# A change to a kernel

A Trainium2 kernel in raw Bass. Each change is traced through the code before it is run; then its result is given, and at the end why.

## The inputs

From the reference program:

~~~python
kernel_name = 'mk_gnn_preln_d4_gnn_r8_98f856'
~~~

The reference program's inputs, by name, type and shape:

~~~text
x: float32 [6250, 256]
src: int32 [100000]
dst: int32 [100000]
edge_type_11: int32 [100000]
L0_gnn_W_l: float32 [256, 256]
L0_gnn_W_r: float32 [256, 256]
L0_gnn_att: float32 [4, 64]
L0_gnn_bias: float32 [256]
L0_gnn_W1: float32 [256, 256]
L0_gnn_b1: float32 [256]
L0_gnn_W2: float32 [256, 256]
L0_gnn_b2: float32 [256]
L0_gnn_gamma1: float32 [256]
L0_gnn_beta1: float32 [256]
L0_gnn_gamma2: float32 [256]
L0_gnn_beta2: float32 [256]
L1_gnn_weight: float32 [256, 256]
L1_gnn_bias: float32 [256]
L1_gnn_alpha: float32 [11, 1]
L2_gnn_W1_msg: float32 [256, 256]
L2_gnn_b1_msg: float32 [256]
L2_gnn_W1_self: float32 [256, 256]
L2_gnn_b1_self: float32 [256]
L2_gnn_W2_msg: float32 [256, 256]
L2_gnn_b2_msg: float32 [256]
L2_gnn_W2_self: float32 [256, 256]
L2_gnn_b2_self: float32 [256]
L3_gnn_W_u: float32 [8, 256]
L3_gnn_b_u: float32 [8]
L3_gnn_W_v: float32 [8, 256]
~~~

## The kernel

This version passes the check below. Parts that the changes do not touch are left out, as marked.

~~~python
from contextlib import ExitStack
import numpy as np
import concourse.bass as bass
from concourse import mybir
F32 = mybir.dt.float32
I32 = mybir.dt.int32
BF16 = mybir.dt.bfloat16
ALU = mybir.AluOpType
ACT = mybir.ActivationFunctionType
AX = mybir.AxisListType
P = 128
N, D, E = (6250, 256, 100000)
NT = -(-N // P)
NP = NT * P
# ... lines 15 to 17 left out
PAIRS = ET // 2
NV = PAIRS + NT - 1
S = 2 * NV
SB = -(-S // P)
SP_ = SB * P
VP = SP_ // 2
VG = 4
NU = NV // VG
# ... lines 26 to 32 stand in the diff
RELS = 11
LN_EPS = BN_EPS = 1e-05
BIG = 1e+30
GT = 7
# ... lines 37 to 40 left out
class Count:
    def __init__(self, sem):
        self.sem, self.base = (sem, 0)
class U:
    def __init__(self, val, c):
        self.val, self.c = (val, c)
class Turn:
    def __init__(self, val, c, total, inside):
        self.val, self.c, self.total, self.inside = val, c, total, inside
    def has(self, lag):
        return self.inside or 0 <= self.c - lag < self.total
    def at(self, lag):
        return U(self.val - lag, self.c - lag)
def turns(eng, total, body, lag, steady=None, written_out=False):
# ... lines 55 to 70 left out
def build(nc, t, out):
    with ExitStack() as top:
        made = {}
        def own(name):
            made[name] = made.get(name, 0) + 1
            return name if made[name] == 1 else f'{name}_{made[name]}'
        def sb(name, shape, dt=F32, ctx=top):
            return ctx.enter_context(nc.sbuf_tensor(own(name), shape, dt))
        def bank(name, ctx):
            return ctx.enter_context(nc.psum_tensor(own(name), [P, 512], F32))
# ... lines 81 to 87 stand in the diff
        def part(region, at, shape):
            n = int(np.prod(shape))
            v = region[:, at:at + n]
            if len(shape) == 2:
                v = v.rearrange('p (a b) -> p a b', b=shape[1])
            elif len(shape) == 3:
                v = v.rearrange('p (a b c) -> p a b c', b=shape[1], c=shape[2])
            return v
        A256, B256, C256 = (tiles(A, D), tiles(B, D), tiles(C, D))
        ident = sb('ident', [P, P])
        iota = sb('iota', [P, P])
        gidx = sb('gidx', [P, ET], I32)
        rel = sb('rel', [P, S])
# ... lines 101 to 106 stand in the diff
        nmr = sb('nmr', [P, NT])
        deg = sb('deg', [P, NT])
# ... lines 109 to 111 left out
        def dram(name, shape, dt=F32):
            return nc.dram_tensor(name, shape, dt).ap()
        T0, T1, T2, T3 = (dram(f'table{i}', [NP, D]) for i in range(4))
# ... lines 115 to 119 left out
        et_d = dram('edge_tile_of_step', [P, SB])
        wgt_d = dram('weights_by_step', [P, S])
# ... lines 122 to 133 stand in the diff
        tr_full = [sem(f's_tr_full{b}') for b in (0, 1)]
        lhs_full = [sem(f's_lhs_full{b}') for b in (0, 1)]
        mid_full = [sem(f's_mid_full{b}') for b in (0, 1)]
# ... lines 137 to 143 stand in the diff
        slot_kept = [sem(f's_slot_kept{b}') for b in range(RING)]
        aux_full = [sem(f's_aux_full{b}') for b in (0, 1)]
        aux_free = [sem(f's_aux_free{b}') for b in (0, 1)]
        ping, pong, stats_done = (sem('s_ping'), sem('s_pong'), sem('s_stats'))
# ... lines 148 to 154 stand in the diff
        def of_visits(eng, table, v0, regs, top):
            eng.load(regs, table[0:1, bass.ds(v0, len(regs))])
            return [eng.snap(r, min_val=0, max_val=top) for r in regs]
        def registers(eng, name, n):
            name = own(f'r_{name}')
            return [eng.alloc_register(f'{name}_{k}') for k in range(n)]
        def at_tile(view, v):
            return view[:, bass.ds(v, 1), :].rearrange('p a c -> p (a c)')
# ... lines 163 to 173 left out
        with ExitStack() as ctx:
            pss = [bank(f'ps_m{i}', ctx) for i in range(2)]
            keys_i = part(A, 0, [ET]).bitcast(I32)
            keys = part(A, 800, [PAIRS])
# ... lines 178 to 197 left out
            with phase() as block:
# ... lines 199 to 249 left out
                def _(v):
# ... lines 251 to 268 left out
                    v.tensor_tensor(keys, keys, lane, ALU.add).then_inc(own_v, 1)
                    v.wait_ge(own_v, 1)
                    v.sem_inc(own_v, -1)
                    v.tensor_scalar(step_i, step_i, 1, None, ALU.logical_shift_right).then_inc(own_v, 1)
# ... lines 273 to 275 left out
                    v.wait_ge(own_v, 1)
# ... lines 277 to 282 stand in the diff
                        v.sem_inc(own_v, -1)
                    v.tensor_tensor(ntf, visit, pair, ALU.subtract)
                    v.tensor_scalar(pair, pair, float(PAIRS - 1), None, ALU.min).then_inc(own_v, 1)
# ... lines 286 to 305 left out
                    for c in range(SB):
# ... lines 307 to 311 left out
                        v.tensor_copy(visits[0:1, 1, c * 64:(c + 1) * 64], pss[1][0:1, 2 * P:3 * P].rearrange('p (k two) -> p k two', two=2)[:, :, 0]).then_inc(own_v, 1)
# ... lines 313 to 315 left out
                    v.tensor_scalar(visits[0:1, 4, :], visits[0:1, 1, :], 2 * RG0 - 1, None, ALU.bitwise_and)
# ... lines 317 to 323 stand in the diff
                    v.tensor_scalar(visits[0:1, 3, :], visits[0:1, 1, :], 1, None, ALU.logical_shift_right).then_inc(own_v, 1)
# ... lines 325 to 327 left out
                    v.wait_ge(hot_full[1], 1)
                    v.sem_inc(hot_full[1], -1)
# ... lines 330 to 367 left out
                def _(te):
# ... lines 369 to 387 left out
                        te.transpose(pss[0][:, 2 * P:3 * P], wrow[:, c, :], ident[:, :]).then_inc(tr_full[0], 1)
# ... lines 389 to 398 stand in the diff
                            v.bn_stats(st[:, bass.ds(u.val, 1), :].rearrange('p a c -> p (a c)'), at_tile(view, u.val))
# ... lines 400 to 431 left out
                    def _(a):
# ... lines 433 to 439 stand in the diff
                mb = sb('mid_bias', [P, 2], F32, ctx) if mid_bias else None
                hs = sb('src_tile', [P, 2, nsrc, D], F32, ctx)
# ... lines 442 to 444 left out
                psO = [bank(f'psO{b}', ctx) for b in (0, 1)]
                psM = [bank(f'psM{b}', ctx) for b in (0, 1)]
# ... lines 447 to 452 stand in the diff
                        sp.sem_inc(aux_full[0], 1)
                        sp.sem_inc(aux_full[1], 1)
                        if save:
                            for g in range(GT):
                                sp.wait_ge(s_add.sem, 2 + (g + 1) * GT + s_add.base)
                                for table, view in save:
                                    sp.dma_start(table[g * GT * P:(g + 1) * GT * P, :].rearrange('(t p) c -> p t c', p=P), view[:, g * GT:(g + 1) * GT, :]).then_inc(s_st.sem, 16)
                                    s_st.base += 16
                            sp.wait_ge(s_st.sem, s_st.base)
# ... lines 462 to 556 left out
                    def _(v):
# ... lines 558 to 579 left out
                        elif self_stages:
# ... lines 581 to 587 left out
                            for t_ in turns(v, NT, 8, 3):
# ... lines 589 to 593 left out
                                    total(t_.at(1))
# ... lines 595 to 601 stand in the diff
                        def _(g):
                            gpsimd(g, rows)
                s_add.base += NT + 2
        def ln_pre(view, keep=None):
            def pre(a, u, hs):
# ... lines 607 to 615 left out
        def segment_softmax(LG, logits, heads, room, peak=None, beside=None, by_step=False):
# ... lines 617 to 628 left out
            with ExitStack() as ctx:
                carry = sb('carry', [P, SB, 3, H], F32, ctx)
                dstrow = sb('dstrow', [P, SB, P], F32, ctx)
                ps = [bank(f'ps_s{b}', ctx) for b in (0, 1)]
# ... lines 633 to 637 left out
                        def _(sp):
                            if h0 == 0:
                                load(sp, dstrow[:, :, :], dst_d.rearrange('p (c e) -> p c e', e=P))
                                if by_step:
                                    load(sp, valid, step_d.rearrange('p (c e) -> p c e', e=P))
                                    load(sp, etcol, et_d, allow_slow_non_contiguous=True)
                                loaded(sp)
                                sp.sem_inc(aux_full[0], 1)
# ... lines 646 to 874 left out
                        def _(a):
                            if beside:
                                beside(a)
                            for h in range(H):
                                a.wait_ge(ping, 1)
                                a.sem_inc(ping, -1)
                                x = a.activation(RL[:, h], RL[:, h], ACT.Exp)
                            x.then_inc(hot_full[0], 1)
# ... lines 883 to 886 left out
        def rows_count(name, n=2):
            return [Count(sem(f's_rows_{name}{b}')) for b in range(n)]
        def add_visits(v, u, regs, acc, ps, width, nbank):
            nt = of_visits(v, node_of, u.val * VG, regs, NT - 1)
            for j in range(VG):
                v.wait_ge(step_full, 1)
                v.sem_inc(step_full, -1)
                v.wait_ge(s_add.sem, u.val * VG + (j + nbank) + s_add.base)
                dst_ = at_tile(acc, nt[j])
                v.tensor_tensor(dst_, dst_, ps[(u.c * VG + j) % nbank][:, 0:width], ALU.add).then_inc(s_add.sem, 1)
        def zero_acc(v, acc_flat, nbank):
            v.memset(acc_flat, 0.0).then_inc(own_v, 1)
            v.wait_ge(own_v, 1)
            v.sem_inc(own_v, -1)
# ... lines 901 to 908 stand in the diff
                if keep:
                    keep(u, b)
# ... lines 911 to 917 stand in the diff
                sp.sem_inc(ring_free[b], 1)
            for b in range(ring):
                sp.sem_inc(ring_free[b], 1)
# ... lines 921 to 928 left out
        def gather(g, table, rows_of, s_rows, ring, per, free, idx):
# ... lines 930 to 934 left out
            def fetch(u):
                at = u.c % ring * wide
                for half in (0, 1):
# ... lines 938 to 940 left out
                    for j in range(per):
                        column = at + half * per + j
                        g.indirect_dma_start(out=rows_of(b * per + j), out_offset=None, in_=table, in_offset=bass.IndirectOffsetOnAxis(ap=idx[:, column:column + 1], axis=0)).then_inc(s_rows[b].sem, 16)
            for t_ in turns(g, steps, ring, 1):
# ... lines 945 to 947 left out
                if t_.has(0):
# ... lines 949 to 963 stand in the diff
                if own:
# ... lines 965 to 970 left out
                def beside(u):
                    return u.c % 2 == 0 and (not isinstance(u.val, int) or u.val // 2 < NT)
                with phase() as block:
                    @block.sync
                    def _(sp):
# ... lines 976 to 980 left out
                        if own:
                            load(sp, W[:, :, :], kchunks(t[own[1]]))
                            load(sp, ownb[:, :], bcast_row(t[own[2]]))
                        if weighted or fold or own:
# ... lines 985 to 991 stand in the diff
                            b = u.c // 2 % 2
                            if beside(u):
                                a.wait_ge(src_free[b], 1)
                                a.sem_inc(src_free[b], -1)
                                a.dma_start(parts[:, b, 0:CHAINS, :], scat.rearrange('(k n) c -> n k c', k=CHAINS)[bass.ds(u.val * (P // 2), P), :, :]).then_inc(s_load[b].sem, 16)
                        def own_fill(u):
                            if beside(u):
                                a.activation(h_tile[:, :], at_tile(own[0], u.val // 2), ACT.Copy).then_inc(mid_full[0], 1)
                        def own_copyT(u):
                            if beside(u):
                                a.wait_ge(tr_full[0], 1)
                                a.sem_inc(tr_full[0], -1)
                                a.activation(hT[:, :, :].rearrange('p k n -> p (k n)'), psH[:, 0:2 * P], ACT.Copy).then_inc(lhs_full[0], 1)
# ... lines 1005 to 1010 left out
                        if fold:
                            for t_ in turns(a, 2 * NT, 4, 0, written_out=True):
# ... lines 1013 to 1034 stand in the diff
                                te.sem_inc(mid_full[0], -1)
                                for k in (0, 1):
                                    x = te.transpose(psH[:, k * P:(k + 1) * P], h_tile[:, k * P:(k + 1) * P], ident[:, :])
                                x.then_inc(tr_full[0], 1)
                        def own_mm(u):
                            if beside(u):
                                te.wait_ge(lhs_full[0], 1)
                                te.sem_inc(lhs_full[0], -1)
                                for k in (0, 1):
                                    x = te.matmul(psW[:, 0:D], hT[:, k, :], W[:, k, :], start=k == 0, stop=k == 1)
                                x.then_inc(res_full[0], 1)
# ... lines 1046 to 1055 stand in the diff
                                te.sem_inc(aux_full[1], -1)
                            for t_ in turns(te, NU, 2, 0, written_out=True):
                                multiply(t_.at(0))
# ... lines 1059 to 1068 stand in the diff
                        if fold:
                            s_add_start(v, NB)
# ... lines 1071 to 1077 stand in the diff
                            else:
                                for j in range(GS):
# ... lines 1080 to 1086 stand in the diff
                                v.sem_inc(res_full[0], -1)
                                v.tensor_tensor(at_tile(own[0], u.val // 2), psW[:, 0:D], ownb[:, :], ALU.add)
# ... lines 1089 to 1093 left out
                        def fold_add(u):
                            if beside(u):
# ... lines 1096 to 1102 stand in the diff
                                v.sem_inc(own_v, -1)
# ... lines 1104 to 1136 stand in the diff
            if fold:
                for b in (0, 1):
                    s_load[b].base += 16 * len(range(b, NT, 2))
        def attention_fetch0(LG, attc, room):
            G = part(room, 0, [RG0 * EG, D])
            rows_by = part(room, RG0 * EG * D, [2, GS * P // 2]).bitcast(BF16)
            spread = part(room, RG0 * EG * D + GS * P, [2, GS * P])
            s_rows = rows_count('att0_', RG0)
            s_keep = [Count(sem(f's_keep{b}')) for b in range(RG0)]
            s_row_in = [sem(f's_row_in{b}') for b in (0, 1)]
            row_free = [sem(f's_row_free{b}') for b in (0, 1)]
            with ExitStack() as ctx:
                idx = sb('gather_rows', [P, 2 * RG0 * EG], I32, ctx)
# ... lines 1150 to 1154 left out
                with phase() as block:
                    @block.sync
                    def _(sp):
                        sp.wait_ge(ping, 1)
                        sp.sem_inc(ping, -1)
                        for h in range(HEADS0):
                            load(sp, attc[h % 2 * 64:h % 2 * 64 + 64, h // 2, h:h + 1], t['L0_gnn_att'][h:h + 1, :].rearrange('a c -> c a'), allow_slow_non_contiguous=True)
                        loaded(sp)
                        sp.sem_inc(pong, 1)
                        def keep(u, b):
# ... lines 1165 to 1171 stand in the diff
                    @block.scalar
                    def _(a):
                        def rows_in(u):
# ... lines 1175 to 1179 left out
                            a.dma_start(rows_by[:, b, :], rrow_d[bass.ds(u.val * 2, GS), :].rearrange('(a q) e -> a (q e)', a=1).partition_broadcast(P).rearrange('p a e -> p (a e)')).then_inc(s_row_in[b], 16)
# ... lines 1181 to 1191 left out
                    def _(te):
                        regs = registers(te, 'nt_att0', VG)
                        def fetch_xr(u):
# ... lines 1195 to 1198 left out
                            nt = te.snap(regs[u.c % VG], min_val=0, max_val=NT - 1)
# ... lines 1200 to 1238 left out
                    def _(v):
# ... lines 1240 to 1251 left out
                        def hots(u):
                            if u.c % VG:
                                return
                            b = u.c // VG % 2
                            v.wait_ge(s_row_in[b], 16)
                            v.sem_inc(s_row_in[b], -16)
                            v.tensor_scalar(spread[:, b, :], rows_by[:, b, :], lane_no[:, 0:1], None, ALU.is_equal).then_inc(hot_ready[b], 1)
# ... lines 1259 to 1261 left out
                        def feats(u):
# ... lines 1263 to 1266 left out
                            slot = v.snap(slots[u.c % VG], min_val=0, max_val=2 * RG0 - 1)
                            group = v.snap(groups[u.c % VG], min_val=0, max_val=NEG)
# ... lines 1269 to 1295 left out
                        for b in (0, 1):
                            v.wait_ge(aux_free[b], 1)
                            v.sem_inc(aux_free[b], -1)
                            v.wait_ge(row_free[b], 1)
# ... lines 1300 to 1314 stand in the diff
                with phase() as block:
                    @block.sync
                    def _(sp):
                        pairs = registers(sp, f'pair_in_{name}', VG)
                        def back(u):
                            b = u.c % LB
                            pair = of_visits(sp, pair_of, u.val * VG, pairs, PAIRS - 1)
                            sp.wait_ge(back_free[b], 1)
# ... lines 1323 to 1350 left out
                    def _(te):
                        def multiply(u):
# ... lines 1353 to 1357 left out
                            for j in range(VG):
# ... lines 1359 to 1365 left out
                                x.then_inc(step_full, 1)
# ... lines 1367 to 1369 left out
                    def _(v):
                        regs = registers(v, f'nt_{name}', VG)
# ... lines 1372 to 1377 stand in the diff
                        for b in (0, 1):
                            v.sem_inc(slot_kept[b], 1)
                        zero_acc(v, acc_flat, NB)
                        def scale(u):
                            b, lb = (u.c % 2, u.c % LB)
                            pair = of_visits(v, pair_of, u.val * VG, pairs, PAIRS - 1)
                            v.wait_ge(s_back_in[lb], 16 * VG)
                            v.sem_inc(s_back_in[lb], -16 * VG)
# ... lines 1386 to 1412 left out
        def grp(view, u, n=GT):
            return view[:, bass.ds(u.val * n, n), :]
        def column_norm(Y, gamma, beta, finish, scale_, gb, beside=None):
# ... lines 1416 to 1423 left out
                    def _(sp):
                        load(sp, gb[:, 0, :], bcast_row(gamma))
                        load(sp, gb[:, 1, :], bcast_row(beta))
                        if beside:
                            beside(sp)
                        sp.wait_ge(s_in.sem, s_in.base)
                        sp.sem_inc(aux_full[0], 1)
                    @block.gpsimd
                    def _(g):
                        g.memset(ones[:, 0, :], 1.0).then_inc(own_p, 1)
                        g.wait_ge(own_p, 1)
                        g.sem_inc(own_p, -1)
                        g.affine_select(out=ones[:, 1, :], in_=ones[:, 0, :], compare_op=ALU.is_ge, fill=0.0, base=TAIL - 1, pattern=[[0, P]], channel_multiplier=-1).then_inc(own_p, 1)
                        g.wait_ge(own_p, 1)
                        g.sem_inc(own_p, -1)
                        g.sem_inc(hot_full[0], 1)
# ... lines 1440 to 1535 left out
        def scatter_pass(SUP, room, table):
            Q = 4
            NQ = S // Q
            RB = 4
# ... lines 1540 to 1553 left out
                earlier = sb('earlier', [P, 2, Q], F32, ctx)
                idx = sb('idx', [P, RB, Q], I32, ctx)
# ... lines 1556 to 1725 left out
        def attention_fetch3(LG, SV, rows_room, T_room):
# ... lines 1727 to 1738 left out
            with ExitStack() as ctx:
                idx = sb('gather_rows', [P, 2 * R3 * GS], I32, ctx)
                psS = [bank(f'psS{b}', ctx) for b in (0, 1)]
                with phase() as block:
# ... lines 1743 to 1767 left out
                    def _(g):
                        gather(g, T4, lambda k: G[:, k, :], s_rows, R3, GS, free3, idx)
                    @block.scalar
                    def _(a):
                        def rows_in(u):
                            b = u.c % 2
                            a.wait_ge(row_free[b], 1)
                            a.sem_inc(row_free[b], -1)
                            a.dma_start(rows_by[:, b, :], rrow_d[bass.ds(u.val * GS, GS), :].rearrange('(a q) e -> a (q e)', a=1).partition_broadcast(P).rearrange('p a e -> p (a e)')).then_inc(s_row_in[b], 16)
                        for t_ in turns(a, NU, 2, 0, written_out=True):
                            rows_in(t_.at(0))
# ... lines 1779 to 1794 left out
                    def _(v):
# ... lines 1796 to 1802 left out
                        def hots(u):
                            b = u.c % 2
                            v.wait_ge(s_row_in[b], 16)
                            v.sem_inc(s_row_in[b], -16)
                            v.tensor_scalar(spread[:, b, :], rows_by[:, b, :], lane_no[:, 0:1], None, ALU.is_equal).then_inc(hot_full[b], 1)
# ... lines 1808 to 1833 left out
                        steady = (NU - first) // R3 * R3
# ... lines 1835 to 1889 left out
        with ExitStack() as L0:
            LG = sb('logits0', [P, SP_, HEADS0], F32, L0)
            attc = sb('att_cols', [P, 2, HEADS0], F32, L0)
# ... lines 1893 to 1901 stand in the diff
                with phase() as block:
                    @block.sync
                    def _(sp):
                        def group(u):
                            sp.wait_ge(src_free[0], 1)
                            sp.sem_inc(src_free[0], -1)
                            sp.dma_start(xl[:, :, :], T0[bass.ds(u.val * (GT * P), GT * P), :].rearrange('(t p) c -> p t c', p=P)).then_inc(s_load[0].sem, 16)
                        for t_ in turns(sp, GT, GT, 0):
                            group(t_.at(0))
                        sp.wait_ge(s_zero.sem, s_zero.base)
# ... lines 1912 to 1923 left out
                    def _(v):
                        v.sem_inc(src_free[0], 1)
# ... lines 1926 to 1931 stand in the diff
                            v.tensor_scalar(x2[:, :, 0:1], hit, -1.0, BIG, ALU.add, ALU.mult).then_inc(own_v, 1)
# ... lines 1933 to 2019 left out
        dense_loop(1, D, w_ffn, copy_pre, post_ffn, mid_bias=True, nrows=1, prepare=(norm_mult, norm_shift))
# ... lines 2021 to 2034 left out
        def post_support(v, u, ps, rows):
# ... lines 2036 to 2043 stand in the diff
                def norm(u):
                    x = a.activation(at_tile(A256, u.val), at_tile(B256, u.val), ACT.Relu, bias=nmr[:, bass.ds(u.val, 1)], scale=rstd[:, bass.ds(u.val, 1)])
                    if u.c % GT == GT - 1:
                        x.then_inc(res_full[0], 1)
                for t_ in turns(a, NT, GT, 0):
                    norm(t_.at(0))
            @block.sync
            def _(sp):
                for g in range(GT):
                    sp.wait_ge(res_full[0], 1)
                    sp.sem_inc(res_full[0], -1)
# ... lines 2055 to 2063 stand in the diff
                load(sp, rows[:, 0, :], bcast_row(t[f'L2_gnn_b{k}_msg']))
# ... lines 2065 to 2076 stand in the diff
            v.scalar_tensor_tensor(out=y, in0=rows[:, 0, :], scalar=dg, in1=y, op0=ALU.mult, op1=ALU.add).then_inc(own_v, 1)
# ... lines 2078 to 2095 stand in the diff
            LG3 = sb('logits3', [P, SP_, HEADS3], F32, L3)
            SV = sb('dst_scores', [P, NT, HEADS3], F32, L3)
# ... lines 2098 to 2104 left out
            def post_uv(v, u, ps, rows):
                v.tensor_tensor(H4[:, bass.ds(u.val, 1), D:WT].rearrange('p a c -> p (a c)'), ps[:, 0:HEADS3], rows[:, 0, 0:HEADS3], ALU.add)
                return v.tensor_copy(at_tile(SV, u.val), ps[:, HEADS3:2 * HEADS3])
            dense_loop(1, 2 * HEADS3, w_uv, pre_uv, post_uv, nrows=1, save=[(T4, H4)])
# ... lines 2109 to 2115 stand in the diff
                    @block.vector
                    def _(v):
                        def final(u):
                            acc = ACC3[:, bass.ds(u.val * GT, GT), :]
                            v.tensor_scalar(rd[:, :, :], acc[:, :, D:WT], 0.5, None, ALU.max).then_inc(own_v, 1)
# ... lines 2121 to 2175 left out
~~~

## The check

Each version is built for the chip and then run in the instruction-level simulator with its race detector on. The run must end, and the outputs must be finite and agree with the reference within bounds. A version can fail by a data race, a semaphore race, a deadlock, NaN or inf, wrong values, a read of memory that it has not written, or a refusal by the build. The simulator fills memory that was never written with NaN and refuses most reads of bytes that still belong to an earlier tile.

## Change 1, to the kernel above

~~~diff
--- before.py
+++ after.py
@@ -26,7 +26,7 @@
 GS = 2 * VG
 EG = 4
 NEG = ET // EG
-RG, RG0 = (6, 8)
+RG, RG0 = (12, 8)
 EROWS = ET - (SB - 1) * P
 HEADS0, HEADS3 = (4, 8)
 WT = D + HEADS3
@@ -81,7 +81,7 @@
         def sem(name):
             return top.enter_context(nc.semaphore(name))
         A = sb('regionA', [P, NT * 264])
-        B = sb('regionB', [P, NT * 265])
+        B = sb('regionB', [P, NT * 266])
         C = sb('regionC', [P, NT * 264])
         def tiles(region, width, cols=None):
             return region[:, 0:NT * width].rearrange('p (t c) -> p t c', c=width)
@@ -101,6 +101,7 @@
         visits = sb('visits', [1, 5, VP], I32)
         node_of, pair_of, slot_of, group_of, slot0_of = (visits[0:1, k, :] for k in range(5))
         visits_by = sb('visits_by_group', [1, NEG], I32)
+        units_by = sb('units_by_group', [1, NEG], I32)
         lane_no = sb('lane_no', [P, 1])
         eps = sb('eps', [P, 1])
         rstd = sb('rstd', [P, NT])
@@ -122,12 +123,14 @@
         srccol_d = dram('sources_by_step', [P, S])
         Eb = dram('edge_rows', [PAIRS, P, 2 * D])
         scat = dram('scatter_sums', [CHAINS * ND, D])
+        x_d = dram('x_kept', [NP, D])
         s_in = Count(sem('s_in'))
         s_meta = sem('s_meta')
         s_tiles = sem('s_tiles')
         s_st = Count(sem('s_st'))
         s_back = Count(sem('s_back'))
         s_zero = Count(sem('s_zero'))
+        s_x = [sem(f's_x{g}') for g in range(GT)]
         own_v, own_a, own_p = (sem(f's_own_{k}') for k in 'vap')
         src_full = [sem(f's_src_full{b}') for b in (0, 1)]
         src_free = [sem(f's_src_free{b}') for b in (0, 1)]
@@ -137,7 +140,7 @@
         act_full = [sem(f's_act_full{b}') for b in (0, 1)]
         res_full = [sem(f's_res_full{b}') for b in (0, 1)]
         res_free = [sem(f's_res_free{b}') for b in (0, 1)]
-        hot_full = [sem(f's_hot_full{b}') for b in (0, 1)]
+        hot_full = [sem(f's_hot_full{b}') for b in range(4)]
         hot_free = [sem(f's_hot_free{b}') for b in (0, 1)]
         idx_full = [sem(f's_idx_full{b}') for b in range(RING)]
         slot_free = [sem(f's_slot_free{b}') for b in range(RING)]
@@ -148,7 +151,8 @@
         step_full = sem('s_step_full')
         s_landed = Count(sem('s_landed'))
         s_used = Count(sem('s_used'))
-        ring_free = [sem(f's_ring_free{b}') for b in range(RG0)]
+        s_units = Count(sem('s_units'))
+        ring_free = [sem(f's_ring_free{b}') for b in range(RG)]
         hot_ready = [sem(f's_hot_ready{b}') for b in (0, 1)]
         s_add = Count(sem('s_add'))
         s_load = [Count(sem(f's_load{b}')) for b in (0, 1)]
@@ -277,6 +281,10 @@
                     v.sem_inc(own_v, -1)
                     v.scalar_tensor_tensor(out=odd, in0=visit, scalar=-2.0, in1=stepno, op0=ALU.mult, op1=ALU.add)
                     v.tensor_scalar(visits_by[0:1, :], keys[0:1, :].rearrange('p (g two) -> p g two', two=2)[:, :, 1], 1.0, None, ALU.add)
+                    v.tensor_scalar(units_by[0:1, :], keys[0:1, :].rearrange('p (g two) -> p g two', two=2)[:, :, 1], float(VG), None, ALU.add).then_inc(own_v, 1)
+                    v.wait_ge(own_v, 1)
+                    v.sem_inc(own_v, -1)
+                    v.tensor_scalar(units_by[0:1, :], units_by[0:1, :], 2, None, ALU.logical_shift_right)
                     for c in range(SB):
                         v.tensor_scalar(below, keys, visit[:, c:c + 1], 0.0, ALU.is_lt, ALU.add, accum_out=pair[:, c:c + 1]).then_inc(own_v, 1)
                         v.wait_ge(own_v, 1)
@@ -317,7 +325,7 @@
                     v.tensor_scalar(visits[0:1, 2, :], visits[0:1, 1, :], 171.0, None, ALU.mult).then_inc(own_v, 1)
                     v.wait_ge(own_v, 1)
                     v.sem_inc(own_v, -1)
-                    v.tensor_scalar(visits[0:1, 2, :], visits[0:1, 2, :], 11, None, ALU.logical_shift_right).then_inc(own_v, 1)
+                    v.tensor_scalar(visits[0:1, 2, :], visits[0:1, 2, :], 12, None, ALU.logical_shift_right).then_inc(own_v, 1)
                     v.wait_ge(own_v, 1)
                     v.sem_inc(own_v, -1)
                     v.scalar_tensor_tensor(out=visits[0:1, 2, :], in0=visits[0:1, 2, :], scalar=float(-2 * RG), in1=visits[0:1, 1, :], op0=ALU.mult, op1=ALU.add)
@@ -389,10 +397,14 @@
                     te.wait_ge(res_free[0], 1)
                     te.sem_inc(res_free[0], -1)
             s_in.base = base_in + 32
-        def ln_stats(view):
+        def ln_stats(view, beside=None):
             with ExitStack() as ctx:
                 st = sb('ln_parts', [P, NT, 6], F32, ctx)
                 with phase() as block:
+                    if beside:
+                        @block.sync
+                        def _(sp):
+                            beside(sp)
                     @block.vector
                     def _(v):
                         def stats(u):
@@ -433,7 +445,7 @@
                         a.wait_ge(ping, 1)
                         a.sem_inc(ping, -1)
                         a.activation(rstd[:, :], rstd[:, :], ACT.Sqrt, bias=eps[:, 0:1]).then_inc(pong, 1)
-        def dense_loop(nsrc, ncols, wload, pre, post, mid_bias=False, nrows=0, save=None, beside=None, self_stages=(), gpsimd=None, prepare=None):
+        def dense_loop(nsrc, ncols, wload, pre, post, mid_bias=False, nrows=0, save=None, beside=None, self_stages=(), gpsimd=None, prepare=None, first_in=None):
             with ExitStack() as ctx:
                 W = sb('weights', [P, max(2 * nsrc, 4 if mid_bias else 2), ncols], F32, ctx)
                 rows = sb('bias_rows', [P, nrows, D], F32, ctx) if nrows else None
@@ -447,6 +459,8 @@
                 with phase() as block:
                     @block.sync
                     def _(sp):
+                        if first_in:
+                            first_in(sp)
                         wload(sp, W, rows, mb)
                         sp.wait_ge(s_in.sem, s_in.base)
                         sp.sem_inc(src_full[0], 1)
@@ -595,7 +609,7 @@
                                 if t_.has(3):
                                     logit(t_.at(3))
                         else:
-                            for t_ in turns(v, NT, 8, 0):
+                            for t_ in turns(v, NT, 8, 0, written_out=first_in is not None):
                                 use(t_.at(0))
                     if gpsimd:
                         @block.gpsimd
@@ -901,8 +915,7 @@
             s_add_start(v, nbank)
         def s_add_start(v, nbank):
             v.sem_inc(s_add.sem, nbank)
-        def landed_groups(sp, s_rows, used, unused, ring, keep=None, kept=None):
-            behind = ring // 2
+        def landed_groups(sp, s_rows, used, unused, ring, behind, by, top, keep=None, kept=None):
             def group(u):
                 b = u.c % ring
                 sp.wait_ge(s_rows[b].sem, (u.val - b) // ring * (16 * EG) + 16 * EG + s_rows[b].base)
@@ -911,7 +924,7 @@
                 sp.sem_inc(s_landed.sem, 1)
             def release(u):
                 b = u.c % ring
-                done = sp.value_load(visits_by[0:1, bass.ds(u.val, 1)], min_val=1, max_val=NV)
+                done = sp.value_load(by[0:1, bass.ds(u.val, 1)], min_val=1, max_val=top)
                 if kept:
                     kept(u, b)
                 sp.wait_ge(used.sem, done + (used.base + unused))
@@ -949,15 +962,17 @@
                     bring(t_.at(0))
                 if t_.has(1):
                     fetch(t_.at(1))
-        def plain_pass(name, table, acc, acc_flat, width, weighted, fold=None, own=None):
-            NB = 4
-            s_rows = rows_count(name, RG)
+        plain_rows = rows_count('plain', RG)
+        def plain_pass(name, table, room, acc, acc_flat, weighted, fold=None, own=None):
+            NB, HB, LATE = (12, 4, 3)
+            s_rows = plain_rows
             with ExitStack() as ctx:
-                G = sb('rows_in', [P, RG * EG, width], F32, ctx)
+                G = part(room, 0, [RG * EG, D])
                 idx = sb('gather_rows', [P, 2 * RG * EG], I32, ctx)
-                hot = sb('hot', [P, 2, GS, P], F32, ctx)
+                hot = sb('hot', [P, HB, GS, P], F32, ctx)
                 wgt = sb('step_weights', [P, S], F32, ctx) if weighted else None
-                ps = [bank(f'ps_p{i}', ctx) for i in range(NB)]
+                banks = [bank(f'ps_p{i}', ctx) for i in range(NB // 2)]
+                ps = [banks[i // 2][:, i % 2 * D:(i % 2 + 1) * D] for i in range(NB)]
                 if fold:
                     parts = part(fold[1], 0, [2, CHAINS + 1, D])
                     total = part(fold[1], 2 * (CHAINS + 1) * D, [D])
@@ -985,7 +1000,7 @@
                             loaded(sp)
                             sp.sem_inc(aux_full[0], 1)
                             sp.sem_inc(aux_full[1], 1)
-                        landed_groups(sp, s_rows, s_add, NB, RG)
+                        landed_groups(sp, s_rows, s_units, 0, RG, RG - 2, units_by, NU)
                     @block.scalar
                     def _(a):
                         def sums_in(u):
@@ -1013,22 +1028,22 @@
                                 sums_in(t_.at(0))
                     @block.gpsimd
                     def _(g):
-                        gather(g, table, lambda k: G[:, k, 0:D], s_rows, RG, EG, ring_free, idx)
+                        gather(g, table, lambda k: G[:, k, :], s_rows, RG, EG, ring_free, idx)
                     @block.tensor
                     def _(te):
-                        slots, groups = registers(te, f'slot_{name}', VG), registers(te, f'group_{name}', VG)
+                        slots, groups = registers(te, f'slot_{name}', VG), registers(te, f'group_{name}', 1)
                         def multiply(u):
-                            b = u.c % 2
+                            b = u.c % HB
                             slot = of_visits(te, slot_of, u.val * VG, slots, 2 * RG - 1)
-                            group = of_visits(te, group_of, u.val * VG, groups, NEG)
+                            last_group, = of_visits(te, group_of, u.val * VG + (VG - 1), groups, NEG)
                             te.wait_ge(hot_full[b], 1)
                             te.sem_inc(hot_full[b], -1)
+                            te.wait_ge(s_add.sem, (u.val + 1) * VG + s_add.base)
+                            te.wait_ge(s_landed.sem, (last_group & 255) + s_landed.base)
                             for j in range(VG):
-                                te.wait_ge(s_landed.sem, (group[j] & 255) + s_landed.base)
-                                te.wait_ge(s_add.sem, u.val * VG + (j + 1) + s_add.base)
                                 for k in (0, 1):
-                                    x = te.matmul(ps[(u.c * VG + j) % NB][:, 0:width], hot[:, b, 2 * j + k, :], at_tile(G, slot[j] * 2 + k), start=k == 0, stop=k == 1)
-                                x.then_inc(step_full, 1)
+                                    x = te.matmul(ps[(u.c * VG + j) % NB], hot[:, b, 2 * j + k, :], at_tile(G, slot[j] * 2 + k), start=k == 0, stop=k == 1)
+                            x.then_inc(s_units.sem, 1)
                         def own_trans(u):
                             if beside(u):
                                 te.wait_ge(mid_full[0], 1)
@@ -1046,10 +1061,12 @@
                         if own:
                             te.wait_ge(aux_full[1], 1)
                             te.sem_inc(aux_full[1], -1)
-                            for t_ in turns(te, NU, 2, 0, steady=2 * (NT - 1), written_out=True):
-                                own_trans(t_.at(0))
-                                multiply(t_.at(0))
-                                own_mm(t_.at(0))
+                            for t_ in turns(te, NU, 4, 1, steady=2 * (NT - 1), written_out=True):
+                                if t_.has(1):
+                                    multiply(t_.at(1))
+                                    own_mm(t_.at(1))
+                                if t_.has(0):
+                                    own_trans(t_.at(0))
                         else:
                             if weighted:
                                 te.wait_ge(aux_full[1], 1)
@@ -1059,10 +1076,6 @@
                     @block.vector
                     def _(v):
                         regs = registers(v, f'nt_{name}', VG)
-                        if width > D:
-                            v.memset(G[:, :, D:width], 1.0).then_inc(own_v, 1)
-                            v.wait_ge(own_v, 1)
-                            v.sem_inc(own_v, -1)
                         if weighted or fold or own:
                             v.wait_ge(aux_full[0], 1)
                             v.sem_inc(aux_full[0], -1)
@@ -1071,7 +1084,7 @@
                         else:
                             zero_acc(v, acc_flat, NB)
                         def hots(u):
-                            b = u.c % 2
+                            b = u.c % HB
                             if weighted:
                                 for j in range(GS):
                                     x = weighted_one_hot(v, hot[:, b, j, :], u.val * GS + j, wgt)
@@ -1080,7 +1093,12 @@
                                     x = one_hot(v, hot[:, b, j, :], u.val * GS + j)
                             x.then_inc(hot_full[b], 1)
                         def adds(u):
-                            add_visits(v, u, regs, acc, ps, width, NB)
+                            nt = of_visits(v, node_of, u.val * VG, regs, NT - 1)
+                            v.wait_ge(s_units.sem, u.val + 1 + s_units.base)
+                            for j in range(VG):
+                                v.wait_ge(s_add.sem, u.val * VG + (j + NB) + s_add.base)
+                                x = at_tile(acc, nt[j])
+                                v.tensor_tensor(x, x, ps[(u.c * VG + j) % NB], ALU.add).then_inc(s_add.sem, 1)
                         def own_out(u):
                             if beside(u):
                                 v.wait_ge(res_full[0], 1)
@@ -1096,7 +1114,7 @@
                                 v.wait_ge(own_v, 1)
                                 v.sem_inc(own_v, -1)
                                 v.sem_inc(src_free[u.c // 2 % 2], 1)
-                                v.wait_ge(s_add.sem, u.val * VG + NB + s_add.base)
+                                v.wait_ge(s_add.sem, max(0, u.val + 1 - LATE) * VG + NB + s_add.base)
                                 x = at_tile(acc, u.val // 2)
                                 v.tensor_tensor(x, x, total, ALU.add).then_inc(own_v, 1)
                                 v.wait_ge(own_v, 1)
@@ -1104,33 +1122,28 @@
                         if fold:
                             for b in (0, 1):
                                 v.sem_inc(src_free[b], 1)
-                            for t_ in turns(v, NU, 4, 1, steady=2 * (NT - 1), written_out=True):
+                            for t_ in turns(v, NU, 4, LATE, steady=2 * (NT - 1), written_out=True):
                                 if t_.has(0):
                                     hots(t_.at(0))
                                 if t_.has(0):
                                     fold_sum(t_.at(0))
-                                if t_.has(1):
-                                    adds(t_.at(1))
+                                if t_.has(LATE):
+                                    adds(t_.at(LATE))
                                 if t_.has(0):
                                     fold_add(t_.at(0))
                             for b in (0, 1):
                                 v.wait_ge(src_free[b], 1)
                                 v.sem_inc(src_free[b], -1)
                         elif own:
-                            for t_ in turns(v, NU, 2, 1, steady=2 * (NT - 1), written_out=True):
+                            for t_ in turns(v, NU, 4, LATE, steady=2 * (NT - 1), written_out=True):
+                                if t_.has(2):
+                                    own_out(t_.at(2))
                                 if t_.has(0):
                                     hots(t_.at(0))
-                                if t_.has(1):
-                                    adds(t_.at(1))
-                                if t_.has(1):
-                                    own_out(t_.at(1))
-                        else:
-                            for t_ in turns(v, NU, 2, 1, written_out=True):
-                                if t_.has(0):
-                                    hots(t_.at(0))
-                                if t_.has(1):
-                                    adds(t_.at(1))
+                                if t_.has(LATE):
+                                    adds(t_.at(LATE))
             s_add.base += NV + NB
+            s_units.base += NU
             s_landed.base += NEG
             for b in range(RG):
                 s_rows[b].base += 16 * EG * len(range(b, NEG, RG))
@@ -1165,7 +1178,7 @@
                             sp.dma_start(Eb[bass.ds(u.val * 2, 2), :, :].rearrange('a p c -> p a c'), G[:, b * EG:(b + 1) * EG, :].rearrange('p (a k) c -> p a (k c)', k=2)).then_inc(s_keep[b].sem, 16)
                         def kept(u, b):
                             sp.wait_ge(s_keep[b].sem, (u.val - b) // RG0 * 16 + 16 + s_keep[b].base)
-                        landed_groups(sp, s_rows, s_used, 0, RG0, keep, kept)
+                        landed_groups(sp, s_rows, s_used, 0, RG0, RG0 // 2, visits_by, NV, keep, kept)
                     @block.gpsimd
                     def _(g):
                         gather(g, T0, lambda k: G[:, k, :], s_rows, RG0, EG, ring_free, idx)
@@ -1300,15 +1313,15 @@
                             v.sem_inc(row_free[b], -1)
             s_landed.base += NEG
             s_used.base += NV
-        def attention_sum(name, LG, heads, head_major, extras, acc, acc_flat, room):
+        LB = 3
+        s_back_in = [sem(f's_back_in{b}') for b in range(LB)]
+        back_free = [sem(f's_back_free{b}') for b in range(LB)]
+        def attention_sum(name, LG, heads, head_major, extras, count, acc, acc_flat, room):
             NB = 4
-            width = D + heads + sum((k for _, k in extras))
-            LB = 3
+            width = D + heads + sum((k for _, k in extras)) + count
             GL = part(room, 0, [LB, VG, 2 * D])
             Gs = part(room, LB * GS * D, [2 * GS, width])
             hot = part(room, LB * GS * D + 2 * GS * width, [2, GS, P])
-            s_back_in = [sem(f's_back_in_{name}{b}') for b in range(LB)]
-            back_free = [sem(f's_back_free_{name}{b}') for b in range(LB)]
             with ExitStack() as ctx:
                 minus = sb('minus_rel', [P, S], F32, ctx)
                 ps = [bank(f'ps_p{i}', ctx) for i in range(NB)]
@@ -1372,6 +1385,10 @@
                         pairs = registers(v, f'pair_{name}', VG)
                         for b in range(LB):
                             v.sem_inc(back_free[b], 1)
+                        if count:
+                            v.memset(Gs[:, :, width - 1:width], 1.0).then_inc(own_v, 1)
+                            v.wait_ge(own_v, 1)
+                            v.sem_inc(own_v, -1)
                         v.tensor_scalar(minus[:, :], rel[:, :], -1.0, None, ALU.mult).then_inc(own_v, 1)
                         v.wait_ge(own_v, 1)
                         v.sem_inc(own_v, -1)
@@ -1893,9 +1910,9 @@
             attention_fetch0(LG, attc, B)
             PK = sb('peaks_last', [P, SP_, HEADS0 + 1], F32, L0)
             segment_softmax(LG, LG[:, :, :], HEADS0, (A, B), peak=PK, by_step=True, beside=lambda a: zero_sums(a, range(3, CHAINS)))
-            WB = D + 2 * HEADS0 + 1
+            WB = D + 2 * HEADS0 + 2
             ACCB = tiles(B, WB)
-            attention_sum('a0', LG, HEADS0, True, [(PK, HEADS0 + 1)], ACCB, B[:, 0:NT * WB], A)
+            attention_sum('a0', LG, HEADS0, True, [(PK, HEADS0 + 1)], 1, ACCB, B[:, 0:NT * WB], A)
             with ExitStack() as ctx:
                 xl = part(A, 0, [GT, D])
                 sm = [sb(f'small{k}', [P, GT, HEADS0], F32, ctx) for k in range(4)]
@@ -1926,6 +1943,7 @@
                         def join(u):
                             acc = ACCB[:, bass.ds(u.val * GT, GT), :]
                             wsum, peak, hit = (acc[:, :, D:D + 4], acc[:, :, D + 4:D + 8], acc[:, :, D + 8:D + 9])
+                            v.tensor_copy(deg[:, bass.ds(u.val * GT, GT)], acc[:, :, D + 9])
                             e, s_, x2, x3 = (k[:, :, :] for k in sm)
                             sl = SL[:, bass.ds(u.val * GT, GT), :]
                             bw = [P, GT, HEADS0]
@@ -2036,8 +2054,15 @@
             return v.tensor_copy(at_tile(A256, u.val), ps[:, 0:D])
         dense_loop(1, D, w_one('L1_gnn_weight'), ln_pre(B256), post_support)
         scatter_pass(A256, C, T1)
-        plain_pass('l1', T1, B256, None, D, True, fold=(t['L1_gnn_bias'], A))
-        ln_stats(B256)
+        plain_pass('l1', T1, C, B256, None, True, fold=(t['L1_gnn_bias'], A))
+        def put_away(sp):
+            for g in range(GT):
+                sp.dma_start(x_d[g * GT * P:(g + 1) * GT * P, :].rearrange('(t p) c -> p t c', p=P), B256[:, g * GT:(g + 1) * GT, :]).then_inc(s_st.sem, 16)
+                s_st.base += 16
+        def bring_back(sp):
+            for g in range(GT):
+                sp.dma_start(B256[:, g * GT:(g + 1) * GT, :], x_d[g * GT * P:(g + 1) * GT * P, :].rearrange('(t p) c -> p t c', p=P)).then_inc(s_x[g], 16)
+        ln_stats(B256, put_away)
         with phase() as block:
             @block.scalar
             def _(a):
@@ -2055,9 +2080,7 @@
                     sp.dma_start(T2[g * GT * P:(g + 1) * GT * P, :].rearrange('(t p) c -> p t c', p=P), A256[:, g * GT:(g + 1) * GT, :]).then_inc(s_st.sem, 16)
                     s_st.base += 16
                 sp.wait_ge(s_st.sem, s_st.base)
-        WC = D + 1
-        ACC1 = tiles(C, WC)
-        plain_pass('l2a', T2, ACC1, C[:, 0:NT * WC], WC, False, own=(A256, 'L2_gnn_W1_self', 'L2_gnn_b1_self'))
+        plain_pass('l2a', T2, B, C256, C[:, 0:NT * D], False, own=(A256, 'L2_gnn_W1_self', 'L2_gnn_b1_self'))
         def conv_weights(k):
             def w(sp, W, rows, mb):
                 load(sp, W[:, 0:2, :], kchunks(t[f'L2_gnn_W{k}_msg']))
@@ -2065,12 +2088,11 @@
             return w
         def sums_pre(acc):
             def pre(a, u, hs):
-                return a.activation(hs[:, 0, :], acc[:, bass.ds(u.val, 1), 0:D].rearrange('p a c -> p (a c)'), ACT.Copy)
+                return a.activation(hs[:, 0, :], at_tile(acc, u.val), ACT.Copy)
             return pre
         def post_conv1(v, u, ps, rows):
             y = at_tile(A256, u.val)
-            dg = ACC1[:, bass.ds(u.val, 1), D:D + 1].rearrange('p a c -> p (a c)')
-            v.tensor_copy(deg[:, bass.ds(u.val, 1)], dg)
+            dg = deg[:, bass.ds(u.val, 1)]
             v.tensor_tensor(y, y, ps[:, 0:D], ALU.add).then_inc(own_v, 1)
             v.wait_ge(own_v, 1)
             v.sem_inc(own_v, -1)
@@ -2078,18 +2100,20 @@
             v.wait_ge(own_v, 1)
             v.sem_inc(own_v, -1)
             return v.scalar_tensor_tensor(out=y, in0=y, scalar=0.1, in1=y, op0=ALU.mult, op1=ALU.max)
-        dense_loop(1, D, conv_weights(1), sums_pre(ACC1), post_conv1, nrows=1, save=[(T3, A256)])
-        plain_pass('l2b', T3, C256, C[:, 0:NT * D], D, False, own=(A256, 'L2_gnn_W2_self', 'L2_gnn_b2_self'))
+        dense_loop(1, D, conv_weights(1), sums_pre(C256), post_conv1, nrows=1, save=[(T3, A256)])
+        plain_pass('l2b', T3, B, C256, C[:, 0:NT * D], False, own=(A256, 'L2_gnn_W2_self', 'L2_gnn_b2_self'))
         def post_conv2(v, u, ps, rows):
-            x = at_tile(B256, u.val)
-            v.tensor_tensor(x, x, at_tile(A256, u.val), ALU.add).then_inc(own_v, 1)
+            x, y = at_tile(B256, u.val), at_tile(A256, u.val)
+            v.scalar_tensor_tensor(out=y, in0=rows[:, 0, :], scalar=deg[:, bass.ds(u.val, 1)], in1=y, op0=ALU.mult, op1=ALU.add).then_inc(own_v, 1)
             v.wait_ge(own_v, 1)
             v.sem_inc(own_v, -1)
-            v.scalar_tensor_tensor(out=x, in0=rows[:, 0, :], scalar=deg[:, bass.ds(u.val, 1)], in1=x, op0=ALU.mult, op1=ALU.add).then_inc(own_v, 1)
+            v.tensor_tensor(y, y, ps[:, 0:D], ALU.add).then_inc(own_v, 1)
             v.wait_ge(own_v, 1)
             v.sem_inc(own_v, -1)
-            return v.tensor_tensor(x, x, ps[:, 0:D], ALU.add)
-        dense_loop(1, D, conv_weights(2), sums_pre(C256), post_conv2, nrows=1)
+            if u.val % GT == 0:
+                v.wait_ge(s_x[u.val // GT], 16)
+            return v.tensor_tensor(x, x, y, ALU.add)
+        dense_loop(1, D, conv_weights(2), sums_pre(C256), post_conv2, nrows=1, first_in=bring_back)
         ln_stats(B256)
         H4 = tiles(A, WT)
         with ExitStack() as L3:
@@ -2109,7 +2133,7 @@
             attention_fetch3(LG3, SV, C, A)
             segment_softmax(LG3, LG3[:, :, :], HEADS3, (A, C))
             ACC3 = tiles(C, WT)
-            attention_sum('a3', LG3, HEADS3, False, [], ACC3, C[:, 0:NT * WT], A)
+            attention_sum('a3', LG3, HEADS3, False, [], 0, ACC3, C[:, 0:NT * WT], A)
             with ExitStack() as ctx:
                 rd = sb('denominators', [P, GT, HEADS3], F32, ctx)
                 with phase() as block:
~~~

### Trace

1. Hunks in order.
- RG goes 6→12. B grows to NT*266. `units_by` [1,NEG] I32, DRAM `x_d`, `s_x` (7) and `s_units` are added; `hot_full` grows to four and `ring_free` to twelve.
- Setup computes `units_by`; the slot divide shifts by 12 instead of 11.
- `ln_stats` gains a sync `beside`; `dense_loop` gains `first_in` and a written-out vector loop.
- `landed_groups` takes `behind, by, top`.
- `plain_pass`: ring G in a region, HB=4 hot buffers, 12 half-bank PSUM slots, one `s_units` increment per unit, LATE=3, reordered own/fold stages, no extra degree column.
- `attention_sum`: shared `s_back_in`/`back_free`, one count column. `join` copies it into `deg`.
- x goes to `x_d` and returns; `post_conv1/2` and the calls change.

2. Sizes. E=100000 needs 782 edge tiles. NEG=ET//EG and NU=NV//VG divide evenly with ET=784 (its line is left out): PAIRS=392, NT=49, NV=440, S=880, SB=7, NU=110, NEG=196.

3. Is the slot still pair mod 24? The quotient is pair*171>>12. The excess per pair is 171/4096−1/24 = 0.0000814; at 391 it is 0.0318, below 1/24=0.0417, so every floor is right. Pair 391: 66861>>12=16, and 391−384=7. The highest tile is 23*2+1=47, inside G's 48. Closed.

4. `units_by`: key+4, then >>2. The last key is 391+48=439, giving 443>>2=110=NU; key 1 gives 1. That is ceil((key+1)/4). The add has an `own_v` wait before the in-place shift. The shift is read by SP only in a later phase. Closed.

5. Ring progress. SP turn c lands group c, then releases c−10. Group c refills the slot of c−12, released at turn c−2. Release of c−10 waits for whole units: its unit may hold three later visits, hence pairs reaching at most c−8, already landed. There is no cycle. Release follows `s_units`, which the last matmul of the unit raises; the Trainium skill's TensorE page says matmuls complete in program order, so the slot is no longer read. Leftover `ring_free` handling is in omitted lines.

6. Does a half-bank layout let PE write a bank that VectorE reads? Unit u uses slots 4u..4u+3 mod 12, thus banks 2(u%3) and 2(u%3)+1. PE waits `s_add` ≥ 4(u+1)+base, and `s_add` starts at 12, so 4(u−2) adds are done: all of unit u−3, the previous user. VectorE starts unit u only after `s_units` ≥ u+1, when both its banks are finished. Unit 0 passes at 12≥4; unit 109 needs 440, met by 428 adds. No bank is shared at once. The second half's `start` clears bits, not data, of the bank (the Trainium skill's PSUM page), and the first half's pair of matmuls is already complete. Closed.

7. Index congruence. `(u.c * VG + j) % 12` would break in a rolled loop of 2 or 4 turns. All three users carry `written_out=True`; the `turns` body is left out. `s_x[u.val // GT]` and `max(0, u.val + 1 - LATE)` also need integers from the same option. Under that reading c is the absolute turn and the indices agree.

8. Hot buffers. hots(u) overwrites buffer u%4, read by unit u−4. VectorE's turn u−1 ran adds(u−4), which waited `s_units` ≥ u−3. So the matmuls had finished. PE unit u needs hots(u) and adds(u−3), both in VectorE turn u or earlier; adds(u−3) needs only unit u−3. No deadlock.

9. Own stages. PE turn w runs multiply(w−1), own_mm(w−1), own_trans(w). VectorE turn w runs own_out(w−2), hots(w), adds(w−3). psW: own_mm(u+2) follows multiply(u+2), which needs hots(u+2), queued behind own_out(u) on VectorE's strict FIFO, and also adds(u−1), queued later still. psH: own_trans(u+2) comes after own_mm(u), which waited for the ScalarE copy. hT is rewritten only after transposes queued behind own_mm(u). own_out(96) runs at turn 98, inside 110. Banks: six plus psH and psW make eight.

10. Fold. At turn u, adds(u−3) has been issued, so 4(u−2) adds are the total; the wait is max(0,u−2)*4+12, which matches. Turns 0 to 2 wait only for the initial 12. fold_add completes on `own_v` before later adds. Closed.

11. Regions. G is 48*256=12288 floats; C has 12936, B 13034. 'l1' uses C after `scatter_pass` used C as its room. 'l2a' and 'l2b' use B, with x saved first. `put_away` raises `s_st` seven times; the next phase waits for the full base, covering those reads and x's arrival in DRAM before any gather writes B. `bring_back` runs a phase after 'l2b'. VectorE waits `s_x[g]` at tiles 0,7,…,42, each covering its seven tiles, before reading x. Each `s_x` is used once.

12. Does `post_conv2` give the same sum? y becomes y+deg*row, then +ps, then x+y: same terms, one PSUM operand, waits between dependent steps. Closed.

13. Count column. Width is 256+4+5+1=266; column 265 is D+9, set to 1.0 in all 16 tiles of Gs before use. Room in A: 6144+4256+2048=12448 ≤ 12936. ACCB is 49*266=13034, exactly B. Summation of ones through the one-hot gives the degree, if `hot` is unweighted and omitted `scale` lines leave the last column alone. `deg` is written by `join`, phases before `post_conv1`.

14. Shared `back_free`: two calls now start with +1 each. A residue from 'a0' would let 'a3' load a buffer early. The end of the vector body is left out; `attention_fetch0` drains even its private `row_free`, which makes a drain plausible. Shared `plain_rows` gains its base after each pass.

15. Space, in attention 0. A+B+C=155624; ident and iota 1024; gidx 3136; rel 3520; visits 8960; two group tables 1568; rstd, nmr, deg 588; lane and eps 8: 174428. Logits 14336, attc 32, peaks 17920, minus 3520: 210236 bytes against about 212992. Omitted tensors prevent a final total; growth here is 980 bytes. In `plain_pass` hot adds 8192 but G's 24576 or more leaves. Semaphores: +14 (`s_x` 7, hot 2, `s_units` 1, ring 4) and −12 (rows 18→12, back 12→6) net +2. `RING`'s definition is omitted, and `RING` may follow RG.

16. Weighing. No printed line yields a failure. The residual risks are the omitted `RING`, the tight SBUF total, and the `back_free` drain, with the build refusal first if any. The riskiest new access is the half-bank PSUM reuse, closed by `te.wait_ge(s_add.sem, (u.val + 1) * VG + s_add.base)` and the unit-level `s_units` wait. The forecast is a pass.

Verdict before the run: it passes the check (chance of passing: 77 in 100).

### Result

The version passed the check. It also gave the right result on a Trainium2 chip.

## Why change 1 passed

A near version failed with a data race:

~~~text
PsumBankConflict: PSUM bank conflict (core 0): PE WRITE(ps_own) and the earlier DVE READ(ps_own) both use PSUM bank 7, partitions 0-31, and nothing orders them: the earlier instruction is DVE instruction #7584 and engine PE is only synchronized with DVE instructions through #7583.
Prior Instruction I-69243 : DVE TensorTensor out=[dt.float32@regionA_set:[[12936, 128], [1, 256]]] in=[dt.float32@ps_own_set:[[512, 128], [1, 256]], dt.float32@own_bias_set:[[256, 128], [1, 256]]] op=AluOpType.add 
[cut]
~~~

From that version to this one:

~~~diff
--- before.py
+++ after.py
@@ -1137,8 +1137,8 @@
                         elif own:
                             for t_ in turns(v, NU, 4, LATE, steady=2 * (NT - 1), written_out=True):
+                                if t_.has(2):
+                                    own_out(t_.at(2))
                                 if t_.has(0):
                                     hots(t_.at(0))
-                                if t_.has(2):
-                                    own_out(t_.at(2))
                                 if t_.has(LATE):
                                     adds(t_.at(LATE))
~~~

The fragile place is the reuse of `psW`, one bank, by `own_out` and `own_mm`, which act on even units. `own_mm(2)` overwrites what `own_out(0)` reads. PE reaches it after `multiply(2)`, whose waits on VectorE's increments are `hot_full[2]` and `te.wait_ge(s_add.sem, (u.val + 1) * VG + s_add.base)`, that is 12 above base. VectorE starts `s_add` at NB = 12, so this wait passes before any add and orders nothing. From u = 3 it needs 4(u+1)−12 adds, hence adds(u−3), which follow own_out(u−2) in the turn.

So at u = 2 only `hot_full` can order the pair. Here `own_out(t_.at(2))` precedes `hots(t_.at(0))`: hots(2) is issued behind own_out(0) on VectorE's strict FIFO.

The near version had `hots` first. Its message says PE is synchronized with DVE only through #7583 and the `ps_own` read is #7584. Likely #7583 is the last instruction of hots(2) and #7584 is own_out(0); the message names no unit. The rule comes from the message and the Trainium skill's PSUM page: two engines must not use one bank × quadrant at once. The version also gave the right result on a chip.

The trace in hindsight. The forecast was right. Step 9 decided it: it puts own_mm(u+2) behind "hots(u+2), queued behind own_out(u)". One support in that step is false: "and also adds(u−1), queued later still". For u = 0 there is no adds(−1), and multiply(2) needs 12, which the starting 12 already meets. So hots alone guards that first reuse. Step 7's "All three users" is a miscount: four loops use that index, two on PE and two on VectorE, and all four carry `written_out=True`. The numbers of steps 3, 4, 6 and 13 recount correctly. Steps 2, 5, 7, 13, 14 and 15 leaned on left-out lines (`ET`, leftover `ring_free`, `turns`, `scale`, the drain of `back_free`, `RING` and other tensors). The pass shows that the build found room and that these doubts caused no detected fault; it does not show the hidden lines.

To carry over. When a PSUM bank is reused across engines in a pipelined loop, check the first reuse separately: a credit semaphore's starting count can satisfy the wait that orders later trips, leaving issue order before another increment as the only protection.
